# A change to a kernel

A Trainium2 kernel in raw Bass. Each change is traced through the code before it is run; then its result is given, and at the end why.

## The inputs

From the reference program:

~~~python
kernel_name = 'mk_vit_tower_d1_tok_img256_2c0ea5'
~~~

The reference program's inputs, by name, type and shape:

~~~text
x: float32 [4, 64, 512, 64]
L0_tok_W: float32 [256, 1152]
L0_attn_W_qkv: float32 [256, 768]
L0_attn_b_qkv: float32 [768]
L0_attn_W_out: float32 [256, 256]
L0_attn_b_out: float32 [256]
L0_ffn_router_w: float32 [8, 256]
L0_ffn_w1: float32 [8, 256, 256]
L0_ffn_b1: float32 [8, 256]
L0_ffn_w2: float32 [8, 256, 256]
L0_ffn_b2: float32 [8, 256]
~~~

## The kernel

This version passes the check below. Parts that the changes do not touch are left out, as marked.

~~~python
from contextlib import ExitStack
import concourse.bass as bass
from concourse import mybir
F32 = mybir.dt.float32
F32R = mybir.dt.float32r
F16 = mybir.dt.float16
I32 = mybir.dt.int32
U32 = mybir.dt.uint32
ALU = mybir.AluOpType
ACT = mybir.ActivationFunctionType
AX = mybir.AxisListType
ds = bass.ds
P = 128
B, C, T, V = 4, 64, 512, 64
D = 256
E = 8
PATCH, STRIDE = 16, 8
NPATCH = T // STRIDE
NT = V * NPATCH
TILES = NT // P
ALL = B * TILES
CHUNK_TILES = 4
CHUNKS = TILES // CHUNK_TILES
CT = CHUNK_TILES * P
KC = C * PATCH // P
ROWS = CT // V * STRIDE // 2 + STRIDE // 2
XC = ROWS * V
XQ = XC // 4
DC = D // P
FREQ = [(0, f) for f in range(PATCH // 2 + 1)] + [(1, f) for f in range(1, PATCH // 2)]
KW = len(FREQ) * C // P
WS = 64.0
KS = 256.0
EPS_LN, EPS_DIV, EPS_NORM = 1e-5, 1e-7, 1e-12
BLOCK = 256
NBLOCKS = 2 * (B * NT // BLOCK + E - 1)
LIST_BLOCKS = B * NT // BLOCK
CAP = B * NT + BLOCK
LISTS = 2 * E
XR = 2 * D + 8
RING = 12
TR = 6
LEAD = TILES + 8
HA = 8
STEPS = ALL + LEAD + 13
SETS = [(0, NBLOCKS // 2), (NBLOCKS // 2, NBLOCKS // 2)]
LATE_COUNT = STEPS - 4
YR = 6
SETUP_LOADS = 16
UC = 3
assert sum(n for _, n in SETS) == NBLOCKS and (SETS[0][1] - E + 1) * BLOCK >= B * NT and YR == 2 * UC
assert LATE_COUNT == ALL + LEAD + 9
def build(nc, a, out):
    ctx = ExitStack()
    with ctx:
        def sb(name, shape, dt, of=ctx):
            return of.enter_context(nc.sbuf_tensor(name, shape, dt))
        def sem(name):
            return ctx.enter_context(nc.semaphore(name))
        xs_rows = [nc.dram_tensor(f"xs_rows{x}", (E * CAP, XR // 2), F32, kind="Internal").ap() for x in range(2)]
        h_rows = nc.dram_tensor("h_rows", (B * NT, D), F32, kind="Internal").ap()
# ... lines 62 to 113 left out
        before = sb("before", [P, LISTS], F16)
# ... lines 115 to 123 left out
        gate = sb("gate", [P, YR, 2], F32)
# ... lines 125 to 182 left out
        xT = [xT_all[:, n] for n in range(UC)]
# ... lines 184 to 187 left out
        def tail(rows, x, dt=F32):
            return rows[:, :, 2 * D:XR].bitcast(dt)[:, :, x]
        def turned(x, d, t, n=1):
            at = t % LEAD * P
            return xnT[:, x, d, at:at + n * P]
        bank = [ctx.enter_context(nc.psum_tensor(f"bank{n}", [P, 512], F32)) for n in range(8)]
        def half(n, s):
            return bank[n][:, D * s:D * s + D]
        logits_at = bank[4][:, 0:4 * E]
# ... lines 197 to 217 left out
        kx_kept, kx_turned, kxT_kept = sem("kx_kept"), sem("kx_turned"), sem("kxT_kept")
        norms_made, norms_rooted, m_summed, m_ready = (
            sem("norms_made"), sem("norms_rooted"), sem("m_summed"), sem("m_ready"))
        p2_made, p1_made, q_rooted = sem("p2_made"), sem("p1_made"), sem("q_rooted")
        p2_used, p1_used, r_q_made = sem("p2_used"), sem("p1_used"), sem("r_q_made")
        var2_made, sd2_made, rstd2_made = sem("var2_made"), sem("sd2_made"), sem("rstd2_made")
# ... lines 224 to 227 left out
        sel_made, ranks_made, slots_made, before_made = (
            sem("sel_made"), sem("ranks_made"), sem("slots_made"), sem("before_made"))
        ranks_read = sem("ranks_read")
        stage_in = [sem(f"stage_in{n}") for n in range(3)]
        w_hi_made, w_lo_made = sem("w_hi_made"), sem("w_lo_made")
        counts_made, blocks_made = sem("counts_made"), sem("blocks_made")
        spare_in, pads_made, pads_stored = sem("spare_in"), sem("pads_made"), sem("pads_stored")
        xg_in = [sem(f"xg_in{n}") for n in range(UC)]
        xg_turned, xT_made = sem("xg_turned"), sem("xT_made")
        up_made, gelu_made, g_split = sem("up_made"), sem("gelu_made"), sem("g_split")
        down_made, y_made = sem("down_made"), sem("y_made")
        rows_summed, base_made = sem("rows_summed"), sem("base_made")
        y_stored = [sem(f"y_stored{n}") for n in range(UC)]
        tanh_made, gates_made = sem("tanh_made"), sem("gates_made")
        def all_meet(eng, k):
            settled(eng)
            eng.drain().then_inc(phase_end, 1)
            eng.wait_ge(phase_end, 5 * k)
            settled(eng)
        def settled(eng):
            eng.sem_inc(waited, 1)
        def three(eng, o, hi, lo, w_hi, w_lo, first, last, free=False):
            eng.matmul(o, hi, w_hi, start=first, stop=False, skip_group_check=free)
            eng.matmul(o, lo, w_hi, start=False, stop=False, skip_group_check=free)
            return eng.matmul(o, hi, w_lo, start=False, stop=last, skip_group_check=free)
        def before_last(i):
            return 32 * ((i - UC) // UC)
        SLOTS = range(NBLOCKS + 3)
        def second(n):
            return n >= SETS[1][0]
        def pieces_at(s):
            return [j for j in (2 * s, 2 * s + 1) if 0 <= j < 10]
        def chain_at(s):
            b, k = divmod(s - TILES, TILES)
            return (b, k) if s >= TILES and b < B else (None, None)
        ALONE = LEAD - 4
        def turn_at(t):
            return half(7 if t < ALONE else 1, 0)
        LAST = (B - 1) * TILES
        def p2_at(u):
            return half(2 if u >= LAST and u % 2 else 6, 0)
        def p1_at(u):
            return half(3 if u >= LAST and u % 2 else 7, 0)
        def p_free(u):
            return u - 1 if u >= LAST + 2 else u
        def row_tile(t):
            return slice(t * P, t * P + P)
        block = ctx.enter_context(nc.Block())
        @block.sync
        def _(sp):
            def load(o, i):
                sp.dma_start(o, i).then_inc(loaded, 16)
            for t, name in ((ident[:], "ident"), (x_raw[:, 0, 0:P], "tri"), (x_raw[:, 0, 128:256], "coef"),
                            (x_raw[:, 0, 256:320], "pair")):
                sp.dma_start(t, a["c_" + name]).then_inc(coef_loaded, 16)
            sp.dma_start(scr[:, 0:2048].rearrange("p (q d) -> p q d", q=KW), a["w_tok"]).then_inc(w_tok_loaded, 16)
            for name, t in (("pick", pick), ("iota_e", iota_e), ("region0", region0),
                            ("thr", thr), ("upto", upto), ("iota_b", iota_b), ("ids_0", ids_0),
# ... lines 286 to 299 left out
            def load_x(c, q):
                sp.wait_ge(x_hi_done, 4 * (c - 1) + q + 1)
                sp.wait_ge(x_lo_done, 4 * (c - 1) + q + 1)
                sp.dma_start(x_raw[:, q, :], a["x"][c][:, q * XQ:(q + 1) * XQ]).then_inc(x_in[q], 16)
            def spill(t):
                sp.wait_ge(h_kept, t + 1)
                sp.dma_start(h_rows[row_tile(t), :], h_a[:, t % HA, :]).then_inc(h_spilled[t % HA], 16)
            def load_h(t):
                sp.wait_ge(h_spilled[t % HA], 16 * (t // HA) + 16)
                if t >= RING:
                    sp.wait_ge(xn2_made, t - RING + 1)
                sp.dma_start(h_b[:, t % RING, :], h_rows[row_tile(t), :]).then_inc(h_in[t % RING], 16)
# ... lines 312 to 328 left out
            def tiles_landed(ring, each, first, last):
                for t in range(first, last):
                    sp.wait_ge(ring[t % RING], each * (t // RING + 1))
            def store_pads(slot):
                sp.wait_ge(pads_made, 1)
                for l in range(slot * E, slot * E + E):
                    at = sp.value_load(pad_u[0:1, l:l + 1], min_val=0, max_val=E * CAP - BLOCK)
                    sp.dma_start(xs_rows[slot][ds(at, BLOCK), :].rearrange("(h p) d -> p h d", p=P), nothing).then_inc(pads_stored, 16)
                sp.dma_start(xs_rows[slot][E * CAP - BLOCK:E * CAP, :]
                             .rearrange("(h p) d -> p h d", p=P), nothing).then_inc(pads_stored, 16)
            def load_block(n):
# ... lines 340 to 347 left out
                if n >= UC:
                    sp.wait_ge(xg_turned, n - UC + 1)
                    sp.wait_ge(gates_made, n - UC + 1)
                    sp.wait_ge(base_made, min(n - UC + 1, SETS[1][0]))
                settled(sp)
                at = sp.value_load(row_u[0:1, n:n + 1], min_val=0, max_val=E * CAP - BLOCK)
                sp.dma_start(xg32[n % UC].rearrange("p (h d) -> p h d", h=2),
                             xs_rows[int(second(n))][ds(at, BLOCK), :].rearrange("(h p) d -> p h d", p=P)).then_inc(xg_in[n % UC], 16)
            def slot(n):
                if n == 0:
                    load_block(0)
                    load_block(1)
                if n + 2 < NBLOCKS:
                    load_block(n + 2)
                if n == 0:
                    store_pads(1)
# ... lines 364 to 378 left out
            for n in range(UC):
                sp.wait_ge(y_stored[n], 32 * len(range(n, NBLOCKS, UC)))
        @block.tensor
        def _(pe):
# ... lines 383 to 406 left out
            def turn(t):
                pe.wait_ge(xn_made, t + 1)
                if 1 <= t < ALONE:
                    pe.wait_ge(xnT_hi_made, t)
                    pe.wait_ge(xnT_lo_made, t)
                if t >= ALONE:
                    pe.wait_ge(k2_made, t)
                for d in range(DC):
                    mm = pe.transpose(turn_at(t)[:, d * P:d * P + P], xn32[:, t % 2, d * P:d * P + P], ident[:, :])
                mm.then_inc(xn_turned, 1)
            def keys(t):
                pe.wait_ge(xnT_hi_made, t + 1)
                pe.wait_ge(xnT_lo_made, t + 1)
                if t >= 1:
                    pe.wait_ge(k2_made, t)
                o = half(1, 1)
                for d in range(DC):
                    three(pe, o, turned(0, d, t), turned(1, d, t), w_k[:, 0, d, :], w_k[:, 1, d, :], d == 0, False)
                pe.matmul(o, first2[:, :], row_k[:, :], start=False, stop=True).then_inc(k_made, 1)
            def add_kx(t):
                pe.wait_ge(k2_hi_made, t + 1)
                pe.wait_ge(k2_lo_made, t + 1)
                if t % TILES == 0 and t > 0:
                    pe.wait_ge(kx_kept, t // TILES)
                for c in range(DC):
                    hi, lo = [k[:, t % 2, c * P:c * P + P] for k in (k2_hi, k2_lo)]
                    mm = three(pe, bank[2 + c][:, 0:D + 1], hi, lo, xn_hi[:, t % 4, 0:D + 1], xn_lo[:, t % 4, 0:D + 1],
                               t % TILES == 0, t % TILES == TILES - 1, free=True)
                mm.then_inc(kx_added, 1)
            def queries(G):
                if G >= 1:
                    pe.wait_ge(q_rooted, G)
                if G >= 4:
                    pe.wait_ge(ranks_read, G - 3)
                for f in range(DC):
                    for d in range(DC):
                        w_hi, w_lo = [w_q[:, x, d, f * P:f * P + P] for x in range(2)]
                        mm = three(pe, bank[4 + f][:, :], w_hi, w_lo, turned(0, d, 4 * G, 4), turned(1, d, 4 * G, 4),
                                   d == 0, d == 1)
                mm.then_inc(q_made, 1)
            def sum_norms(G):
                pe.wait_ge(q4_split, G + 1)
                pe.wait_ge(q2_made, G + 1)
                if G % CHUNKS == 0:
                    pe.wait_ge(norms_rooted, G // CHUNKS + 1)
                for t in range(4):
                    o = s4_at[:, 2 * t:2 * t + 2]
                    pe.matmul(o, q4_hi[:, t * P:t * P + P], ones_r[:, :], start=True, stop=False)
                    mm = pe.matmul(o, q4_lo[:, t * P:t * P + P], ones_r[:, :], start=False, stop=True)
                mm.then_inc(s4_made, 1)
            def product_2(u):
                b = u // TILES
                if u % TILES == 0:
                    pe.wait_ge(m_ready, b + 1)
                pe.wait_ge(q2_split, u + 1)
                if u >= 1:
                    pe.wait_ge(p2_used, p_free(u))
                for c in range(DC):
                    mm = three(pe, p2_at(u), q2_hi[:, u % 2, c, :], q2_lo[:, u % 2, c, :], m_at[:, b % 2, 0, c, :],
                               m_at[:, b % 2, 1, c, :], c == 0, c == 1)
                mm.then_inc(p2_made, 1)
            def product_1(u):
                if u == 0:
                    pe.wait_ge(xnT_hi_made, ALONE)
                    pe.wait_ge(xnT_lo_made, ALONE)
                if u >= 1:
                    pe.wait_ge(p1_used, p_free(u))
                if u == LAST:
                    pe.wait_ge(kx_kept, B)
                o = p1_at(u)
                for d in range(DC):
                    three(pe, o, turned(0, d, u), turned(1, d, u), w_vo[:, 0, d, :], w_vo[:, 1, d, :], d == 0, False)
                pe.matmul(o, first2[:, :], row_o[:, :], start=False, stop=True).then_inc(p1_made, 1)
# ... lines 480 to 513 left out
            def route(G):
                pe.wait_ge(xn2T_made, 4 * G + 4)
                if G + 3 < ALL // 4:
                    pe.wait_ge(q2_made, G + 4)
                if G >= 1:
                    pe.wait_ge(ranks_read, G)
                for t in range(4 * G, 4 * G + 4):
                    o = logits_at[:, E * (t % 4):E * (t % 4) + E]
                    for d in range(DC):
                        hi, lo = [xn2T[:, t % TR, (2 * x + d) * P:(2 * x + d) * P + P] for x in range(2)]
                        mm = three(pe, o, hi, lo, w_r[:, 0, d, :], w_r[:, 1, d, :], d == 0, d == 1)
                mm.then_inc(logits_made, 1)
            def ranks(G):
                pe.wait_ge(sel_made, G + 1)
                if G >= 1:
                    pe.wait_ge(before_made, G)
                lists = hot[:].rearrange("p t s e -> p t (s e)")
                pe.matmul(ranks_at, earlier[:, :], lists, start=True, stop=False)
                for t in range(3):
                    pe.matmul(ranks_at[:, t + 1:4, :], ones16[:, :], lists[:, t, :].unsqueeze(1).to_broadcast([P, 3 - t, LISTS]),
                              start=False, stop=False)
                pe.matmul(ranks_at, ones16[:, :], before[:, :].unsqueeze(1).to_broadcast([P, 4, LISTS]), start=False, stop=True)\
                  .then_inc(ranks_made, 1)
            def turn_kx(b):
# ... lines 538 to 541 left out
                for c in range(DC):
                    for d in range(DC):
                        mm = pe.transpose(bank[0][:, d * D + c * P:d * D + c * P + P], kxs[:, c, d * P:d * P + P], ident[:, :])
                mm.then_inc(kx_turned, 1)
                pe.wait_ge(k4_added, (b + 1) * TILES)
# ... lines 547 to 551 left out
            def sum_m(b):
                pe.wait_ge(kxT_kept, b + 1)
                pe.wait_ge(h_kept, min(b * TILES + TILES + 8, ALL))
                if b >= 1:
                    pe.wait_ge(xn2T_made, (b + 1) * TILES - LEAD + 2)
                for c in range(DC):
                    for d in range(DC):
                        mm = pe.matmul(half(0, c), kxT[:, d * D + c * P:d * D + c * P + P], w_vo32[:, d, :],
                                       start=d == 0, stop=d == 1)
                mm.then_inc(m_summed, 1)
            def count(o, chunks):
                pe.wait_ge(before_made, chunks)
                pe.matmul(o[:, 0:LISTS], ones16[:, :], before[:, :], start=True, stop=True).then_inc(counts_made, 1)
            def turn_block(n):
                if n == 0:
                    pe.wait_ge(m_ready, B)
                if n >= 1:
                    pe.wait_ge(xT_made, n)
                pe.wait_ge(xg_in[n % UC], 16 * (n // UC) + 16)
                o = bank[0][:, :].bitcast(F16)
                for hh in range(2):
                    for x in range(4):
                        mm = pe.transpose(o[:, x * BLOCK + hh * P:x * BLOCK + hh * P + P],
                                          xg[n % UC][:, hh, x * P:x * P + P], ident16[:, :])
                mm.then_inc(xg_turned, 1)
            def expert(n):
                return pe.value_load(blk_e[0:1, n:n + 1], min_val=0, max_val=E - 1)
            def up(n, e):
                if n == 0:
                    pe.wait_ge(w_lo_made, 10)
                    pe.wait_ge(xn2T_made, ALL)
                    pe.wait_ge(p2_used, ALL)
                    pe.wait_ge(p1_used, ALL)
                pe.wait_ge(xT_made, n + 1)
                if n >= 2:
                    pe.wait_ge(gelu_made, n - 1)
                for f in range(DC):
                    for d in range(DC):
                        w_hi, w_lo = [w_1[:, x, ds(e, 1), d, f * P:f * P + P].rearrange("p o n -> p (o n)")
                                      for x in range(2)]
                        mm = three(pe, half(1 + n % 2, f), w_hi, w_lo, xT[n % UC][:, d, :], xT[n % UC][:, 2 + d, :],
                                   d == 0, d == 1)
                mm.then_inc(up_made, 1)
            def down(n, e):
                pe.wait_ge(g_split, n + 1)
                if n >= 1:
                    pe.wait_ge(y_made, n)
                for hh in range(2):
                    o = half(3, hh)
                    for f in range(DC):
                        hi, lo = [x[n % UC][:, f * BLOCK + hh * P:f * BLOCK + hh * P + P] for x in (g_hi, g_lo)]
                        w_hi, w_lo = [w_2[:, x, ds(e, 1), f, :].rearrange("p o n -> p (o n)") for x in range(2)]
                        three(pe, o, hi, lo, w_hi, w_lo, f == 0, False)
                    mm = pe.matmul(o, first2[:, :], row_2[:, ds(e, 1), :].rearrange("p o n -> p (o n)"),
                                   start=False, stop=True)
                mm.then_inc(down_made, 1)
            expert_of = {}
            def slot(n):
                if n < NBLOCKS:
                    turn_block(n)
                if 0 <= n - 1 < NBLOCKS:
                    expert_of[n - 1] = expert(n - 1)
                    up(n - 1, expert_of[n - 1])
                if 0 <= n - 2 < NBLOCKS:
                    down(n - 2, expert_of[n - 2])
            for s in range(STEPS):
# ... lines 618 to 655 left out
        def _(act):
            def w_tok_high(j):
                act.wait_ge(w_made, j + 1)
                for k in (2 * j, 2 * j + 1):
                    ins = act.activation(w_tok[:, 0, k, :], half(j, k % 2), ACT.Copy)
                ins.then_inc(w_kept, 1)
            w_tok_high(0)
            w_tok_high(1)
            for q in range(4):
                act.wait_ge(x_in[q], 16)
                act.activation(x_hi[:, 0, q * XQ:(q + 1) * XQ], x_raw[:, q, :], ACT.Copy).then_inc(x_hi_done, 1)
            w_tok_high(2)
            w_tok_high(3)
            act.wait_ge(w_made, KC // 2 + 2)
            act.activation(w_vo32[:], bank[4][:, :].rearrange("p (c n) -> p c n", c=DC), ACT.Copy)
            act.activation(bvo[:], half(5, 0), ACT.Copy).then_inc(w_kept, 1)
            all_meet(act, 1)
            def normalise(t):
                act.wait_ge(rstd_made, t // 4 + 1)
                if t >= 2:
                    act.wait_ge(xn_turned, t - 1)
                    act.wait_ge(xn_lo_made, t - 1)
                if t >= 4:
                    act.wait_ge(kx_added, t - 3)
                settled(act)
                act.activation(xn32[:, t % 2, :], h_a[:, t % HA, :], ACT.Identity, scale=rstd[:, t % 4:t % 4 + 1],
                               bias=norm_by[:, t % 4:t % 4 + 1]).then_inc(xn_made, 1)
                act.wait_ge(xn_made, t + 1)
                act.activation(xn_hi[:, t % 4, 0:D], xn32[:, t % 2, :], ACT.Copy).then_inc(xn_hi_made, 1)
            def keys_high(t):
                act.wait_ge(k_scaled, t + 1)
                if t >= 2:
                    act.wait_ge(kx_added, t - 1)
                act.activation(k2_hi[:, t % 2, :], k2[:, t % 2, :], ACT.Copy, scale=k_scale[:, t % 2:t % 2 + 1])\
                   .then_inc(k2_hi_made, 1)
            def fourth_keys(t):
                if t >= 2:
                    act.wait_ge(k4_added, t - 1)
                act.activation(k4[:, t % 2, :], k2[:, t % 2, :], ACT.Square, scale=k_scale[:, t % 2:t % 2 + 1])\
                   .then_inc(k4_made, 1)
            def x_high(c, q):
                act.wait_ge(x_in[q], 16 * c + 16)
                if c >= 2:
                    act.wait_ge(h_made, 4 * (c - 1))
                act.activation(x_hi[:, c % 2, q * XQ:(q + 1) * XQ], x_raw[:, q, :], ACT.Copy).then_inc(x_hi_done, 1)
            def keep_h(g):
                act.wait_ge(h_made, g + 1)
                if g >= LEAD + 6:
                    act.wait_ge(xn2_turned, g - LEAD - 5)
                if g >= HA:
                    act.wait_ge(h_spilled[g % HA], 16 * (g // HA))
                act.activation(h_a[:, g % HA, :], half(0, 0), ACT.Copy).then_inc(h_kept, 1)
            def xnT_high(t):
                act.wait_ge(xn_turned, t + 1)
                if t >= LEAD:
                    act.wait_ge(p1_made, t - LEAD + 1)
                at = t % LEAD * P
                act.activation(xnT[:, 0, :, at:at + P], turn_at(t).rearrange("p (c t) -> p c t", c=DC), ACT.Copy)\
                   .then_inc(xnT_hi_made, 1)
            def square_keys(t):
                act.wait_ge(k_made, t + 1)
                if t >= 2:
                    act.wait_ge(k2_lo_made, t - 1)
                act.activation(k2[:, t % 2, :], half(1, 1), ACT.Square, scale=1.0 / WS, accum_out=k2s[:, t % 2:t % 2 + 1])\
                   .then_inc(k2_made, 1)
            def squares(G):
                act.wait_ge(q_made, G + 1)
                if G >= 2:
                    act.wait_ge(q2_split, 4 * (G - 1))
                for f in range(DC):
                    ins = act.activation(q2[:, G % 2, f, :], bank[4 + f][:, :], ACT.Square, scale=1.0 / WS,
                                         bias=col_q[:, f:f + 1])
                ins.then_inc(q2_made, 1)
            def fourth_powers(G):
                act.wait_ge(q2_made, G + 1)
                if G >= 1:
                    act.wait_ge(q4_summed, G)
                if G % CHUNKS == 1:
                    act.wait_ge(m_ready, G // CHUNKS + 1)
                act.activation(q4[:].rearrange("p c t -> p (c t)"), q2[:, G % 2].rearrange("p c t -> p (c t)"), ACT.Square)\
                   .then_inc(q4_made, 1)
            def q4_high(G):
                act.wait_ge(q4_summed, G + 1)
                if G >= 1:
                    act.wait_ge(s4_made, G)
                act.activation(q4_hi[:], q4s[:], ACT.Copy).then_inc(q4_hi_made, 1)
            def q2_high(u):
                act.wait_ge(q2_made, u // 4 + 1)
                if u >= 2:
                    act.wait_ge(p2_made, u - 1)
                at = u % 4 * P
                act.activation(q2_hi[:, u % 2], q2[:, u // 4 % 2, :, at:at + P], ACT.Copy).then_inc(q2_hi_made, 1)
            def root_norms(G):
                act.wait_ge(s4_made, G + 1)
                if G >= 1:
                    act.wait_ge(r_q_made, G)
                act.activation(q_n[:, :], s4_at[:, 0:8:2], ACT.Sqrt).then_inc(q_rooted, 1)
            def normalise_2(t):
                s = t % 4
                act.wait_ge(rstd2_made, t // 4 + 1)
                if t >= 2:
                    act.wait_ge(xn2_lo_made, t - 1)
                settled(act)
                act.activation(xn2_32[:, t % 2, :], h_b[:, t % RING, :], ACT.Identity, scale=rstd2[:, s:s + 1],
                               bias=norm_by2[:, s:s + 1]).then_inc(xn2_made, 1)
            def finish_rows(t):
                act.wait_ge(xn2_made, t + 1)
                if t >= RING:
                    act.wait_ge(rows_stored[t % RING], 32 * (t // RING))
                act.activation(xrow[:, t % RING, 0:D], xn2_32[:, t % 2, :], ACT.Copy).then_inc(xn2_hi_made, 1)
            def keep_turned(t):
                act.wait_ge(xn2_turned, t + 1)
                if t >= TR:
                    act.wait_ge(logits_made, (t - TR) // 4 + 1)
                act.activation(xn2T[:, t % TR, :], half(0, 1).bitcast(F16), ACT.Copy).then_inc(xn2T_made, 1)
            def weights_high(j):
                act.wait_ge(stage_in[j % 3], 16 * (j // 3) + 16)
                w, e = (w_1, w_2)[j % 2], (j - 2) // 2 * 2
                act.activation(w[:, 0, e:e + 2].rearrange("p e c d -> p (e c d)"), stage[j % 3], ACT.Copy, scale=WS)\
                   .then_inc(w_hi_made, 1)
            def gelu(n):
                e = act.value_load(blk_e[0:1, n:n + 1], min_val=0, max_val=E - 1)
                act.wait_ge(up_made, n + 1)
                if n >= UC:
                    act.wait_ge(g_split, n - UC + 1)
                for f in range(DC):
                    ins = act.activation(g32[n % UC][:, f * BLOCK:f * BLOCK + BLOCK], half(1 + n % 2, f), ACT.Gelu,
                                         scale=1.0 / WS, bias=col_1[:, ds(e, 1), f:f + 1].rearrange("p o n -> p (o n)"))
                ins.then_inc(gelu_made, 1)
            def tanh(n):
                act.wait_ge(xg_in[n % UC], 16 * (n // UC) + 16)
                if n >= YR:
                    act.wait_ge(gates_made, n - YR + 1)
                act.activation(tanh_g[:, n % YR, :], tail(xg[n % UC], 0), ACT.Tanh, scale=0.5 / WS).then_inc(tanh_made, 1)
            def keep_y(n):
                act.wait_ge(down_made, n + 1)
                act.wait_ge(gates_made, n + 1)
                if n >= YR:
                    act.wait_ge(y_stored[n % UC], before_last(n))
                for hh in range(2):
                    ins = act.activation(y[n % YR][:, hh * D:hh * D + D], half(3, hh), ACT.Copy,
                                         scale=gate[:, n % YR, hh:hh + 1])
                ins.then_inc(y_made, 1)
            def base(n):
                r = n % YR
                act.wait_ge(rows_summed, n + 1)
                for hh in range(2):
                    o = y[r][:, hh * D:hh * D + D]
                    ins = act.activation(o, o, ACT.Identity, scale=tail(xg[n % UC], 2)[:, hh:hh + 1],
                                         bias=tail(xg[n % UC], 3)[:, hh:hh + 1])
                ins.then_inc(base_made, 1)
            def slot(n):
                if n == 1:
                    act.wait_ge(blocks_made, 1)
                    settled(act)
                if n == SETS[1][0] + 1:
                    act.wait_ge(blocks_made, 2)
                    settled(act)
                if 0 <= n - 1 < NBLOCKS:
                    gelu(n - 1)
                if n < NBLOCKS:
                    tanh(n)
                if 0 <= n - 1 < SETS[1][0]:
                    base(n - 1)
                if SETS[1][0] <= n - 2 < NBLOCKS:
                    keep_y(n - 2)
            for s in range(STEPS):
                u = s - LEAD
                if 0 <= u - 5 < ALL:
                    normalise_2(u - 5)
                if 0 <= s - 6 < ALL:
                    keys_high(s - 6)
                if 0 <= s - 4 < ALL:
                    normalise(s - 4)
                if 0 <= s - 6 < ALL:
                    fourth_keys(s - 6)
# ... lines 832 to 864 left out
                if k == 6:
                    act.wait_ge(kx_turned, b + 1)
                    act.wait_ge(q4_summed, b * CHUNKS + 1)
                    act.activation(kxT[:], bank[0][:, :], ACT.Copy).then_inc(kxT_kept, 1)
                    act.wait_ge(norms_made, b + 1)
                    act.activation(minv[:, 0, :], norms_at[:, 0:4:2], ACT.Sqrt).then_inc(norms_rooted, 1)
                for j in pieces_at(s - ALL - 9):
                    if j >= 2:
# ... lines 873 to 877 left out
        def _(dve):
# ... lines 879 to 902 left out
            for c in range(DC):
                ins = dve.tensor_copy(scr[:, 5652 + c * P:5652 + c * P + P], bv_col[:, 2 + c:3 + c].to_broadcast([P, P]))
            ins.then_inc(coef_made, 1)
            dve.tensor_scalar(first2[:, :], ones16[:, :], pick[:, 0:1], None, ALU.mult)
            dve.drain()
# ... lines 908 to 930 left out
            def split(hi, lo, x):
                dve.drain()
                dve.tensor_copy(hi, x)
                dve.drain()
                dve.tensor_tensor(lo, x, hi, ALU.subtract)
            def rows(o, x, hi, lo):
                split(hi, lo, x)
                dve.drain()
                dve.tensor_scalar(o, hi, pick[:, 0:1], None, ALU.mult)
                dve.drain()
                dve.scalar_tensor_tensor(out=o, in0=lo, scalar=pick[:, 1:2], in1=o, op0=ALU.mult, op1=ALU.add)
# ... lines 942 to 947 left out
            def w_tok_low(j):
                dve.wait_ge(w_kept, j + 1)
                for k in (2 * j, 2 * j + 1):
                    dve.tensor_tensor(w_tok[:, 1, k, :], half(j, k % 2), w_tok[:, 0, k, :].bitcast(F32), ALU.subtract)
# ... lines 952 to 968 left out
            def variances(mv, st, made):
                dve.drain()
                for s in range(4):
                    ins = dve.bn_aggr(mv[:, s, :], st[:, s, :])
                ins.then_inc(made, 1)
            def scales(sd, rstd, norm_by, mv, rooted, value, made):
                dve.wait_ge(rooted, value)
                dve.reciprocal(rstd[:, :], sd[:, :])
                dve.drain()
                dve.scalar_tensor_tensor(out=norm_by[:, :], in0=mv[:, :, 0], scalar=-1.0, in1=rstd[:, :],
                                         op0=ALU.mult, op1=ALU.mult).then_inc(made, 1)
            def scales_back(G):
                dve.wait_ge(sd2_made, G + 1)
                dve.tensor_scalar(back2[:, G % 2, :, 0], sd2[:, :], 1.0, None, ALU.add)
                dve.tensor_copy(back2[:, G % 2, :, 1], mv2[:, :, 0])
            def xn_low(t):
                dve.wait_ge(xn_hi_made, t + 1)
                dve.tensor_tensor(xn_lo[:, t % 4, 0:D], xn32[:, t % 2, :], xn_hi[:, t % 4, 0:D], ALU.subtract)\
                   .then_inc(xn_lo_made, 1)
            def k2_low(t):
                dve.wait_ge(k2_hi_made, t + 1)
                dve.scalar_tensor_tensor(out=k2_lo[:, t % 2, :], in0=k2[:, t % 2, :], scalar=k_scale[:, t % 2:t % 2 + 1],
                                         in1=k2_hi[:, t % 2, :], op0=ALU.mult, op1=ALU.subtract).then_inc(k2_lo_made, 1)
            def x_low(c, q):
                dve.wait_ge(x_hi_done, 4 * c + q + 1)
                dve.tensor_tensor(x_lo[:, c % 2, q * XQ:(q + 1) * XQ], x_raw[:, q, :],
                                  x_hi[:, c % 2, q * XQ:(q + 1) * XQ].bitcast(F32), ALU.subtract).then_inc(x_lo_done, 1)
            def h_stats(g):
                dve.wait_ge(h_kept, g + 1)
                settled(dve)
                dve.bn_stats(st[:, g % 4, :], h_a[:, g % HA, :])
            def xnT_low(t):
                dve.wait_ge(xnT_hi_made, t + 1)
                at = t % LEAD * P
                dve.tensor_tensor(xnT[:, 1, :, at:at + P], turn_at(t).rearrange("p (c t) -> p c t", c=DC),
                                  xnT[:, 0, :, at:at + P], ALU.subtract).then_inc(xnT_lo_made, 1)
            def key_scale(t):
                s = t % 2
                dve.wait_ge(k2_made, t + 1)
                dve.tensor_scalar(k_eps[:, :], k2s[:, s:s + 1], EPS_DIV, 1.0 / KS, ALU.add, ALU.mult)
                dve.drain()
                if t >= 2:
                    dve.wait_ge(k4_made, t - 1)
                dve.reciprocal(k_scale[:, s:s + 1], k_eps[:, :]).then_inc(k_scaled, 1)
            def keep_kx(b):
                dve.wait_ge(kx_added, (b + 1) * TILES)
                if b >= 1:
                    dve.wait_ge(kx_turned, b)
                settled(dve)
                for c in range(DC):
                    ins = dve.tensor_copy(kxs[:, c, :], bank[2 + c][:, 0:D + 1])
                ins.then_inc(kx_kept, 1)
            def sum_q4(G):
                dve.wait_ge(q4_made, G + 1)
                dve.tensor_tensor(q4s[:], q4[:, 0, :], q4[:, 1, :], ALU.add).then_inc(q4_summed, 1)
            def q4_low(G):
                dve.wait_ge(q4_hi_made, G + 1)
                dve.tensor_tensor(q4_lo[:], q4s[:], q4_hi[:].bitcast(F32), ALU.subtract).then_inc(q4_split, 1)
            def q2_low(u):
                dve.wait_ge(q2_hi_made, u + 1)
                at = u % 4 * P
                dve.tensor_tensor(q2_lo[:, u % 2], q2[:, u // 4 % 2, :, at:at + P], q2_hi[:, u % 2].bitcast(F32),
                                  ALU.subtract).then_inc(q2_split, 1)
            def invert_norms(b):
                dve.wait_ge(norms_rooted, b + 1)
                dve.tensor_scalar(minv[:, 1, :], minv[:, 0, :], 1.0 / KS, EPS_NORM, ALU.mult, ALU.max)
                dve.drain()
                dve.reciprocal(minv[:, 0, :], minv[:, 1, :])
                dve.drain()
                dve.tensor_scalar(minv[:, 1, :], minv[:, 0, :], 1.0 / (KS * float(NT) ** 0.5), None, ALU.mult)
            def make_m(b):
# ... lines 1040 to 1047 left out
                for c in range(DC):
                    ins = dve.scalar_tensor_tensor(out=m_at[:, b % 2, 1, c, :], in0=m32[:, c, :], scalar=minv[:, 1, c:c + 1],
                                                   in1=m_at[:, b % 2, 0, c, :].bitcast(F32), op0=ALU.mult, op1=ALU.subtract)
                ins.then_inc(m_ready, 1)
            def add_attention(u):
                hi_ = h_b[:, u % RING, :]
# ... lines 1054 to 1066 left out
            def scales_of_queries(G):
                dve.wait_ge(q_rooted, G + 1)
                dve.tensor_scalar(q_guard[:, :], q_n[:, :], EPS_NORM * EPS_DIV, None, ALU.max)
                dve.drain()
                dve.reciprocal(r_q[:, :], q_guard[:, :]).then_inc(r_q_made, 1)
            def xn2_low(t):
                dve.wait_ge(xn2_hi_made, t + 1)
                dve.tensor_tensor(xrow[:, t % RING, D:2 * D], xn2_32[:, t % 2, :], xrow[:, t % RING, 0:D], ALU.subtract)\
                   .then_inc(xn2_lo_made, 1)
            def choose(G):
# ... lines 1077 to 1083 left out
                for s in range(4):
                    ins = dve.max_index(top_i[:, s, :], top[:, s, :], logits_at[:, E * s:E * s + E])
                ins.then_inc(logits_read, 1)
                dve.tensor_tensor(tail(rows, 0), top[:, :, 0], top[:, :, 1], ALU.subtract)
                dve.tensor_copy(tail(rows, 1, U32), ids_f[:, :])
# ... lines 1089 to 1097 left out
            def read_ranks(G):
                dve.wait_ge(ranks_made, G + 1)
                dve.tensor_tensor(pos[:, :, :], ranks_at, region0[:, :].unsqueeze(1).to_broadcast([P, 4, LISTS]), ALU.add)\
                   .then_inc(ranks_read, 1)
# ... lines 1102 to 1114 left out
            def weights_low(j):
                w, e = (w_1, w_2)[j % 2], (j - 2) // 2 * 2
                dve.wait_ge(w_hi_made, j - 1)
                dve.scalar_tensor_tensor(out=w[:, 1, e:e + 2].rearrange("p e c d -> p (e c d)"), in0=stage[j % 3], scalar=WS,
                                         in1=w[:, 0, e:e + 2].rearrange("p e c d -> p (e c d)"),
                                         op0=ALU.mult, op1=ALU.subtract).then_inc(w_lo_made, 1)
            def biases_down(j):
                hi, lo = [g[:].rearrange("p n d -> p (n d)")[:, 0:4 * D] for g in (g_hi_all, g_lo_all)]
                dve.wait_ge(stage_in[j % 3], 16 * (j // 3) + 16)
                dve.tensor_scalar(stage[j % 3], stage[j % 3], WS, None, ALU.mult)
                rows(row_2[:, j * 4:j * 4 + 4, :].rearrange("p e d -> p (e d)"), stage[j % 3], hi, lo)
                dve.drain().then_inc(w_lo_made, 1)
            def keep_counts(o):
                dve.wait_ge(counts_made, 1)
                settled(dve)
                dve.tensor_copy(cnt[:, :, 0:E], o[:, 0:LISTS].rearrange("p (s e) -> p s e", s=2))
                dve.drain()
                dve.tensor_tensor(pad_u[:, :].rearrange("p (s e) -> p s e", s=2), cnt[:, :, 0:E],
                                  region0[:, :].rearrange("p (s e) -> p s e", s=2), ALU.add).then_inc(pads_made, 1)
# ... lines 1134 to 1147 left out
            N = SETS[0][1]
            ge, ge_by = [ge_all[:, n, :].rearrange("p (n e) -> p n e", e=E) for n in range(2)]
            row0, n_valid = [per_block_all[:, n, :] for n in range(2)]
            def per_block(o, by):
                dve.drain()
                dve.tensor_tensor(ge_by, ge, by.unsqueeze(1).to_broadcast([P, N, E]), ALU.mult)
                dve.drain()
                dve.tensor_reduce(o, ge_by, AX.X, ALU.add)
            def block_rows(k):
                now = slice(k * N, k * N + N)
                dve.tensor_tensor(ge, iota_b[:, :].unsqueeze(2).to_broadcast([P, N, E]),
                                  cum[:, :].unsqueeze(1).to_broadcast([P, N, E]), ALU.is_ge)
                per_block(row0, adj[:, 0, :])
                dve.drain()
                dve.scalar_tensor_tensor(out=row0, in0=iota_b[:, :], scalar=float(BLOCK), in1=row0, op0=ALU.mult, op1=ALU.add)
                dve.tensor_reduce(b_e[:, now], ge, AX.X, ALU.add)
                dve.drain()
                dve.tensor_scalar(row_u[:, now], row0, float(E * CAP - BLOCK), None, ALU.min)
                dve.tensor_scalar(blk_e[:, now], b_e[:, now], float(E - 1), None, ALU.min)
                dve.drain().then_inc(blocks_made, 1)
# ... lines 1168 to 1178 left out
                dve.drain()
                dve.tensor_scalar(mask[:, now, :], valid, -1.0, None, ALU.mult)
                dve.tensor_scalar(invalid, valid, -1.0, 1.0, ALU.mult, ALU.add)
                if k == 0:
                    dve.wait_ge(spare_in, 16)
                dve.drain()
                dve.tensor_tensor(spare_u[:, now, :], invalid, spare[:, now, :], ALU.mult)
                dve.drain()
            def turned_block(n):
                dve.wait_ge(xg_turned, n + 1)
                if n >= UC:
                    dve.wait_ge(up_made, n - UC + 1)
                dve.tensor_copy(xT[n % UC].rearrange("p c t -> p (c t)"), bank[0][:, :].bitcast(F16)).then_inc(xT_made, 1)
            def split_g(n):
                s = n % UC
                dve.wait_ge(gelu_made, n + 1)
                if n >= UC:
                    dve.wait_ge(down_made, n - UC + 1)
                dve.tensor_copy(g_hi[s], g32[s])
                dve.drain()
                dve.tensor_tensor(g_lo[s], g32[s], g_hi[s], ALU.subtract).then_inc(g_split, 1)
            def gates(n):
                s, r = n % UC, n % YR
                if n >= YR:
                    dve.wait_ge(y_stored[s], before_last(n))
                dve.wait_ge(tanh_made, n + 1)
                dve.tensor_scalar(gate[:, r, :], tanh_g[:, r, :], (-0.5 if second(n) else 0.5) / WS, 0.5 / WS, ALU.mult, ALU.add)
                dve.tensor_tensor(kept_id[:, :], tail(xg[s], 1, U32), mask[:, n, :].bitcast(U32), ALU.bitwise_and)
                dve.drain()
                dve.tensor_tensor(row_at[:, r, :], kept_id[:, :], spare_u[:, n, :], ALU.bitwise_or).then_inc(gates_made, 1)
            def sum_rows(n):
                x = xg[n % UC]
                dve.tensor_tensor(y[n % YR].rearrange("p (h d) -> p h d", h=2), x[:, :, 0:D], x[:, :, D:2 * D], ALU.add)\
                   .then_inc(rows_summed, 1)
            def add_expert(n):
                r = n % YR
                dve.wait_ge(base_made, n + 1)
                dve.wait_ge(down_made, n + 1)
                for hh in range(2):
                    o = y[r][:, hh * D:hh * D + D]
                    ins = dve.scalar_tensor_tensor(out=o, in0=half(3, hh), scalar=gate[:, r, hh:hh + 1], in1=o,
                                                   op0=ALU.mult, op1=ALU.add)
                ins.then_inc(y_made, 1)
            def slot(n):
                if n < NBLOCKS:
                    turned_block(n)
                if 0 <= n - 1 < NBLOCKS:
                    split_g(n - 1)
                if n < NBLOCKS:
                    gates(n)
                if n < SETS[1][0]:
                    sum_rows(n)
                if 0 <= n - 2 < SETS[1][0]:
                    add_expert(n - 2)
                if n == 4:
                    block_counts(1)
                if n == 8:
                    block_rows(1)
                if n == 12:
                    block_masks(1)
            for s in range(STEPS):
                u = s - LEAD
                b, k = chain_at(s)
                if k == 6:
# ... lines 1243 to 1249 left out
                if s == LATE_COUNT + 1:
                    dve.memset(nothing, 0.0)
                    dve.wait_ge(kx_added, ALL)
                    dve.wait_ge(k4_added, ALL)
                    keep_counts(bank[7])
                    block_counts(0)
                    block_rows(0)
# ... lines 1257 to 1304 left out
                for j in pieces_at(s - ALL - 9):
                    if j >= 2:
                        weights_low(j)
                    else:
                        biases_down(j)
            for n in SLOTS:
# ... lines 1311 to 1313 left out
        def _(pool):
            all_meet(pool, 1)
            def add_k4(t):
                p = t // TILES % 2
                pool.wait_ge(k4_made, t + 1)
                if t % TILES == 0:
                    if t >= 2 * TILES:
                        pool.wait_ge(norms_made, t // TILES - 1)
                    settled(pool)
                    pool.tensor_copy(k4acc[:, p, :], k4[:, t % 2, :]).then_inc(k4_added, 1)
                else:
                    pool.wait_ge(k4_added, t)
                    settled(pool)
                    pool.tensor_tensor(k4acc[:, p, :], k4acc[:, p, :], k4[:, t % 2, :], ALU.add).then_inc(k4_added, 1)
            def scatter(t):
                pool.wait_ge(slots_made, t // 4 + 1)
                settled(pool)
                for x in range(2):
                    pool.indirect_dma_start(xs_rows[x], bass.IndirectOffsetOnAxis(slot_u[:, t // 4 % 2, t % 4, x:x + 1], 0),
                                            xrow[:, t % RING, :].bitcast(F32), None).then_inc(rows_stored[t % RING], 16)
            def add_block(n):
                r = n % YR
                pool.wait_ge(y_made, n + 1)
                if n == SETS[1][0]:
                    for x in range(UC):
                        pool.wait_ge(y_stored[x], 32 * len(range(x, n, UC)))
                elif n >= UC:
                    pool.wait_ge(y_stored[n % UC], 32 * (n // UC))
                settled(pool)
                for hh in range(2):
                    pool.indirect_dma_start(out, bass.IndirectOffsetOnAxis(row_at[:, r, hh:hh + 1], 0),
                                            y[r][:, hh * D:hh * D + D], None,
                                            compute_op=ALU.add if second(n) else ALU.bypass)\
                        .then_inc(y_stored[n % UC], 16)
            for s in range(STEPS):
                u = s - LEAD
# ... lines 1350 to 1353 left out
            for n in SLOTS[3:]:
                add_block(n - 3)
            all_meet(pool, 2)
def kernel(x, L0_tok_W, L0_attn_W_qkv, L0_attn_b_qkv, L0_attn_W_out, L0_attn_b_out, L0_ffn_router_w,
           L0_ffn_w1, L0_ffn_b1, L0_ffn_w2, L0_ffn_b2):
# ... lines 1359 to 1361 left out
    def cols(w, n):
        return w.reshape(n, P, -1).transpose(1, 0, 2)
    x = np.asarray(x)
    xp = np.pad(x, ((0, 0), (0, 0), (0, PATCH - STRIDE), (0, 0)), mode="edge")
# ... lines 1366 to 1414 left out
    ins = {k: nc.dram_tensor(k + "_in", v.shape, F32, kind="ExternalInput").ap() for k, v in arrays.items()}
    out = nc.dram_tensor("out", (B * NT + UC * BLOCK, D), F32, kind="ExternalOutput").ap()
# ... lines 1417 to 1421 left out
~~~

## The check

Each version is built for the chip and then run in the instruction-level simulator with its race detector on. The run must end, and the outputs must be finite and agree with the reference within bounds. A version can fail by a data race, a semaphore race, a deadlock, NaN or inf, wrong values, a read of memory that it has not written, or a refusal by the build. The simulator fills memory that was never written with NaN and refuses most reads of bytes that still belong to an earlier tile.

## Change 1, to the kernel above

~~~diff
--- before.py
+++ after.py
@@ -237,6 +237,7 @@
         up_made, gelu_made, g_split = sem("up_made"), sem("gelu_made"), sem("g_split")
         down_made, y_made = sem("down_made"), sem("y_made")
         rows_summed, base_made = sem("rows_summed"), sem("base_made")
+        y2_made, xT2_made = sem("y2_made"), sem("xT2_made")
         y_stored = [sem(f"y_stored{n}") for n in range(UC)]
         tanh_made, gates_made = sem("tanh_made"), sem("gates_made")
         def all_meet(eng, k):
@@ -270,6 +271,20 @@
             return half(3 if u >= LAST and u % 2 else 7, 0)
         def p_free(u):
             return u - 1 if u >= LAST + 2 else u
+        def y_ready(eng, n):
+            if second(n):
+                eng.wait_ge(y2_made, n - SETS[1][0] + 1)
+            else:
+                eng.wait_ge(y_made, n + 1)
+        def xT_ready(eng, n):
+            if second(n):
+                eng.wait_ge(xT2_made, n - SETS[1][0] + 1)
+            else:
+                eng.wait_ge(xT_made, n + 1)
+        def block_turn_at(n):
+            return bank[5 * (n % 2)][:, :].bitcast(F16)
+        def down_at(n, hh):
+            return half(3 * (1 + n % 2), hh)
         def row_tile(t):
             return slice(t * P, t * P + P)
         block = ctx.enter_context(nc.Block())
@@ -565,10 +580,13 @@
             def turn_block(n):
                 if n == 0:
                     pe.wait_ge(m_ready, B)
-                if n >= 1:
-                    pe.wait_ge(xT_made, n)
+                if n == 1:
+                    pe.wait_ge(q_rooted, ALL // 4)
+                    pe.wait_ge(norms_rooted, B)
+                if n >= 2:
+                    xT_ready(pe, n - 2)
                 pe.wait_ge(xg_in[n % UC], 16 * (n // UC) + 16)
-                o = bank[0][:, :].bitcast(F16)
+                o = block_turn_at(n)
                 for hh in range(2):
                     for x in range(4):
                         mm = pe.transpose(o[:, x * BLOCK + hh * P:x * BLOCK + hh * P + P],
@@ -582,7 +600,7 @@
                     pe.wait_ge(xn2T_made, ALL)
                     pe.wait_ge(p2_used, ALL)
                     pe.wait_ge(p1_used, ALL)
-                pe.wait_ge(xT_made, n + 1)
+                xT_ready(pe, n)
                 if n >= 2:
                     pe.wait_ge(gelu_made, n - 1)
                 for f in range(DC):
@@ -594,10 +612,10 @@
                 mm.then_inc(up_made, 1)
             def down(n, e):
                 pe.wait_ge(g_split, n + 1)
-                if n >= 1:
-                    pe.wait_ge(y_made, n)
+                if n >= 2:
+                    y_ready(pe, n - 2)
                 for hh in range(2):
-                    o = half(3, hh)
+                    o = down_at(n, hh)
                     for f in range(DC):
                         hi, lo = [x[n % UC][:, f * BLOCK + hh * P:f * BLOCK + hh * P + P] for x in (g_hi, g_lo)]
                         w_hi, w_lo = [w_2[:, x, ds(e, 1), f, :].rearrange("p o n -> p (o n)") for x in range(2)]
@@ -793,9 +811,14 @@
                 if n >= YR:
                     act.wait_ge(y_stored[n % UC], before_last(n))
                 for hh in range(2):
-                    ins = act.activation(y[n % YR][:, hh * D:hh * D + D], half(3, hh), ACT.Copy,
+                    ins = act.activation(y[n % YR][:, hh * D:hh * D + D], down_at(n, hh), ACT.Copy,
                                          scale=gate[:, n % YR, hh:hh + 1])
-                ins.then_inc(y_made, 1)
+                ins.then_inc(y2_made, 1)
+            def turned_block(n):
+                act.wait_ge(xg_turned, n + 1)
+                if n >= UC:
+                    act.wait_ge(up_made, n - UC + 1)
+                act.activation(xT[n % UC].rearrange("p c t -> p (c t)"), block_turn_at(n), ACT.Copy).then_inc(xT_made, 1)
             def base(n):
                 r = n % YR
                 act.wait_ge(rows_summed, n + 1)
@@ -811,12 +834,14 @@
                 if n == SETS[1][0] + 1:
                     act.wait_ge(blocks_made, 2)
                     settled(act)
+                if n < SETS[1][0]:
+                    turned_block(n)
                 if 0 <= n - 1 < NBLOCKS:
                     gelu(n - 1)
                 if n < NBLOCKS:
                     tanh(n)
-                if 0 <= n - 1 < SETS[1][0]:
-                    base(n - 1)
+                if n < SETS[1][0]:
+                    base(n)
                 if SETS[1][0] <= n - 2 < NBLOCKS:
                     keep_y(n - 2)
             for s in range(STEPS):
@@ -1188,7 +1213,7 @@
                 dve.wait_ge(xg_turned, n + 1)
                 if n >= UC:
                     dve.wait_ge(up_made, n - UC + 1)
-                dve.tensor_copy(xT[n % UC].rearrange("p c t -> p (c t)"), bank[0][:, :].bitcast(F16)).then_inc(xT_made, 1)
+                dve.tensor_copy(xT[n % UC].rearrange("p c t -> p (c t)"), block_turn_at(n)).then_inc(xT2_made, 1)
             def split_g(n):
                 s = n % UC
                 dve.wait_ge(gelu_made, n + 1)
@@ -1208,6 +1233,9 @@
                 dve.tensor_tensor(row_at[:, r, :], kept_id[:, :], spare_u[:, n, :], ALU.bitwise_or).then_inc(gates_made, 1)
             def sum_rows(n):
                 x = xg[n % UC]
+                dve.wait_ge(xg_in[n % UC], 16 * (n // UC) + 16)
+                if n >= YR:
+                    dve.wait_ge(y_stored[n % UC], before_last(n))
                 dve.tensor_tensor(y[n % YR].rearrange("p (h d) -> p h d", h=2), x[:, :, 0:D], x[:, :, D:2 * D], ALU.add)\
                    .then_inc(rows_summed, 1)
             def add_expert(n):
@@ -1216,18 +1244,18 @@
                 dve.wait_ge(down_made, n + 1)
                 for hh in range(2):
                     o = y[r][:, hh * D:hh * D + D]
-                    ins = dve.scalar_tensor_tensor(out=o, in0=half(3, hh), scalar=gate[:, r, hh:hh + 1], in1=o,
+                    ins = dve.scalar_tensor_tensor(out=o, in0=down_at(n, hh), scalar=gate[:, r, hh:hh + 1], in1=o,
                                                    op0=ALU.mult, op1=ALU.add)
                 ins.then_inc(y_made, 1)
             def slot(n):
-                if n < NBLOCKS:
+                if SETS[1][0] <= n < NBLOCKS:
                     turned_block(n)
+                if n < SETS[1][0]:
+                    sum_rows(n)
                 if 0 <= n - 1 < NBLOCKS:
                     split_g(n - 1)
                 if n < NBLOCKS:
                     gates(n)
-                if n < SETS[1][0]:
-                    sum_rows(n)
                 if 0 <= n - 2 < SETS[1][0]:
                     add_expert(n - 2)
                 if n == 4:
@@ -1333,7 +1361,7 @@
                                             xrow[:, t % RING, :].bitcast(F32), None).then_inc(rows_stored[t % RING], 16)
             def add_block(n):
                 r = n % YR
-                pool.wait_ge(y_made, n + 1)
+                y_ready(pool, n)
                 if n == SETS[1][0]:
                     for x in range(UC):
                         pool.wait_ge(y_stored[x], 32 * len(range(x, n, UC)))
~~~

### Trace

1. Hunks in diff order.
 - Two new semaphores, `y2_made` and `xT2_made`.
 - Helpers: `y_ready` and `xT_ready` pick a semaphore by set; `block_turn_at(n)` is bank 0 or 5; `down_at(n, hh)` is bank 3 or 6.
 - PE `turn_block`: waits for `q_rooted` and `norms_rooted` at n = 1, waits on block n-2 in place of n-1, writes bank 0/5.
 - PE `up`: `xT_ready(pe, n)`.
 - PE `down`: waits for y of n-2, writes bank 3/6.
 - ACT: `keep_y` reads `down_at` and increments `y2_made`; new `turned_block` writes `xT` and increments `xT_made`.
 - ACT `slot`: adds `turned_block(n)` for n < 71; `base(n)` replaces `base(n - 1)`.
 - DVE: `turned_block` reads `block_turn_at` and increments `xT2_made`; `sum_rows` gains two waits and moves ahead of `split_g`; `add_expert` reads `down_at`; `turned_block` runs only for n >= 71.
 - Pool: `y_ready(pool, n)`.

2. Constants. TILES = 32, ALL = 128, NBLOCKS = 2 * (64 + 7) = 142, SETS[1][0] = 71, UC = 3, YR = 6, LEAD = 40, STEPS = 181.

3. Do the split semaphores count correctly? `xT_made` comes from ACT for n = 0..70, 71 increments in all. `xT2_made` comes from DVE for n = 71..141. PE `up(70)` waits for `xT_made` 71; `up(71)` waits for `xT2_made` 1; `up(141)` waits for 71, which is the full count. `y_made` comes from DVE `add_expert` for 0..70, and `y2_made` from ACT `keep_y` for 71..141. Pool block 70 waits for `y_made` 71 and block 71 for `y2_made` 1. Each semaphore has one incrementing engine, so no wait can be met by a mixture.

4. Turn banks. Even n uses bank 0, odd n bank 5. `turn_block(2)` overwrites bank 0 after `xT_ready(pe, 0)`, that is `xT_made` >= 1. `turn_block(72)` waits for `xT_made` 71 (block 70, bank 0). `turn_block(73)` waits for `xT2_made` 1 (block 71, bank 5). While ACT or DVE reads block n, PE may turn only n+1, in the other bank. No shared bank remains.

5. Who used bank 5 before block 1? `queries` writes `bank[4 + f]`, read by `squares`; `q_rooted` 32 follows `s4_made` 32, which follows `q2_made` 32, so those reads are over. The places of `s4_at`, `norms_at` and `ranks_at` are left out. `root_norms` is the printed reader of `s4_at`, covered by `q_rooted` 32. The printed ACT Sqrt reads `norms_at`, covered by `norms_rooted` 4. If `ranks_at` is there, its reader `read_ranks` precedes `keep_counts` and `block_rows(0)` on DVE; the row addresses it makes feed block loads, and PE waits for `xg_in[1]`. The visible part of `load_block` does not show the `blocks_made` wait, as `load_block` is partly left out; `value_load(row_u...)` needs it, and its lines are unchanged. Bank 5 closes on that basis.

6. Down banks. 3 * (1 + n % 2) gives 3 for even n and 6 for odd n. Bank 6 held `p2_at`. PE `up(0)` waits for `p2_used` ALL and `p1_used` ALL before any `down`, so banks 6 and 3 are released. Bank 3 also held the kx sums, released by `kx_kept` B in `product_1(LAST)`. `down(2)` waits for `y_made` 1; `down(72)` for `y_made` 71; `down(73)` for `y2_made` 1. The late count uses bank 7 (`keep_counts(bank[7])`) and `up` uses banks 1 and 2. The four pairs are disjoint.

7. Is the two-group use of a down bank sound? Half 0's accumulation ends with `stop=True` before half 1's first matmul sets start. The Trainium skill's PSUM page says that start clears the bits of the whole bank, not its data; a finished group loses nothing. The same holds in bank 6.

8. Ring `xT`, three slots. ACT `turned_block(3)` waits for `up_made` 1, so `up(0)` has read slot 0. At the handover DVE writes slot 71 % 3 = 2, last written by ACT for block 68 and read by `up(68)`; the wait is `up_made` 69, and `up(68)` itself waited for `xT_made` 69. The write-after-write is ordered transitively.

9. ACT operand legality. The copy reads 1024 fp16 values from PSUM and writes 4 * 256 = 1024 to SBUF. ScalarE may read PSUM at any dtype at an aligned address; the copy is exact through fp32. The first write of `xT` now comes from ACT instead of DVE. Where `xT_all` lives is left out; the ACT write is behind `xg_turned`, which is behind the block load and the late DVE results.

10. `sum_rows` lost its implied wait, since DVE `turned_block` used to wait for `xg_turned` first. Is the block landed? The new line `dve.wait_ge(xg_in[n % UC], 16 * (n // UC) + 16)` gives 16 for n = 0..2, 32 for 3, and 384 for n = 70 (70 // 3 = 23). One DMA at a time increments each semaphore, so the full count means landed.

11. `sum_rows` also moved before `gates`, which held the ring wait for `y`. Block 6 writes `y[0]`, last stored for block 0. New wait: `y_stored[0]` >= 32 * ((6 - 3) // 3) = 32, both stores of block 0. For n = 70: `y_stored[1]` >= 32 * 22 = 704, and blocks 1, 4, ..., 64 are 22 blocks. Pool waits for block n-3 before adding to the same semaphore, so partial counts of two blocks do not mix.

12. Is `xg` released too early? `load_block(n + 3)` waits for `xg_turned`, `gates_made` and `base_made` of n. `base(n)` waits for `rows_summed` n+1, so `sum_rows(n)` has read `xg`. `base(n)` reads the tail after `tanh(n)` waited for `xg_in` on ACT. From load 73 on, the cap of 71 on `base_made` covers block 70, and later blocks have no base.

13. Can `base(n)` in slot n create a cycle? ACT slot n runs `turned_block(n)`, `gelu(n-1)`, `tanh(n)`, `base(n)`. DVE slot n runs `sum_rows(n)` first, then `split_g(n-1)` (needs `gelu(n-1)`), `gates(n)` (needs `tanh(n)`), `add_expert(n-2)`. `sum_rows(n)` needs only a load and a store of block n-6, whose y came in DVE slot n-4. PE slot n runs turn n (needs xT of n-2), up n-1 (xT of n-1, gelu of n-3), down n-2 (split in DVE slot n-1, y of n-4 in DVE slot n-2). Every edge points backwards.

14. Handover slots. ACT slot 72 waits for `blocks_made` 2, made in DVE slot 8. DVE slot 71 turns block 71; PE slot 72 runs `up(71)`. PE slot 73 runs `down(71)`; ACT slot 73 runs `keep_y(71)` and raises `y2_made` to 1; PE slot 75 runs `down(73)`, which needs it. `keep_y(71)` needs `y_stored[2]` >= 32 * 22, blocks 2..65, already issued by Pool. `tanh(73)` needs load 73, which needs blocks up to 70. No cycle.

15. `keep_y` and `add_expert` values. Both read `down_at(n, hh)` with the same index as `down(n)`. `add_expert` still waits for `base_made` n+1, so the in-place base scaling has finished. The `gate` it reads was written two slots earlier, with drains in between. Values are unchanged.

16. First write of `y` now needs only `xg_in[0]`, not `xg_turned`. An alias of `y` is in left-out lines. The load depends on the counts, hence on PE `count`, after the routing of all tiles; earlier PE reads finish before it. No printed access contradicts this.

17. Weighing: no count, bank or ring step produced a fault. The riskiest new access is the early `sum_rows` write into `y`, closed by its `y_stored[n % UC]` wait; next is bank 5 at n = 1, closed by `q_rooted`, `norms_rooted` and the load chain. The remaining risk lies in the unprinted placement of buffers. The forecast is a pass.

Verdict before the run: it passes the check (chance of passing: 87 in 100).

### Result

The version passed the check. It also gave the right result on a Trainium2 chip.

## Why change 1 passed

A near version failed with a semaphore race:

~~~text
SemaphoreRace: Activation (I-38765) increments semaphore 221:y_made from 71 to 72 and is not ordered after Pool (I-51810)'s wait for it >= 71, which can be met by DVE (I-48665) (incremented it to 71) and also by this update: on hardware the wait may pass after either.
~~~

From that version to this one (the hunks that bear on the fault; 3 others are left out):

~~~diff
--- before.py
+++ after.py
@@ -238,4 +238,5 @@
         down_made, y_made = sem("down_made"), sem("y_made")
         rows_summed, base_made = sem("rows_summed"), sem("base_made")
+        y2_made, xT2_made = sem("y2_made"), sem("xT2_made")
         y_stored = [sem(f"y_stored{n}") for n in range(UC)]
         tanh_made, gates_made = sem("tanh_made"), sem("gates_made")
@@ -271,4 +272,14 @@
         def p_free(u):
             return u - 1 if u >= LAST + 2 else u
+        def y_ready(eng, n):
+            if second(n):
+                eng.wait_ge(y2_made, n - SETS[1][0] + 1)
+            else:
+                eng.wait_ge(y_made, n + 1)
+        def xT_ready(eng, n):
+            if second(n):
+                eng.wait_ge(xT2_made, n - SETS[1][0] + 1)
+            else:
+                eng.wait_ge(xT_made, n + 1)
         def block_turn_at(n):
             return bank[5 * (n % 2)][:, :].bitcast(F16)
@@ -603,5 +614,5 @@
                 pe.wait_ge(g_split, n + 1)
                 if n >= 2:
-                    pe.wait_ge(y_made, n - 1)
+                    y_ready(pe, n - 2)
                 for hh in range(2):
                     o = down_at(n, hh)
@@ -803,5 +814,5 @@
                     ins = act.activation(y[n % YR][:, hh * D:hh * D + D], down_at(n, hh), ACT.Copy,
                                          scale=gate[:, n % YR, hh:hh + 1])
-                ins.then_inc(y_made, 1)
+                ins.then_inc(y2_made, 1)
             def turned_block(n):
                 act.wait_ge(xg_turned, n + 1)
@@ -1351,5 +1362,5 @@
             def add_block(n):
                 r = n % YR
-                pool.wait_ge(y_made, n + 1)
+                y_ready(pool, n)
                 if n == SETS[1][0]:
                     for x in range(UC):
~~~

The place most easily broken is the handover from block 70 to block 71, where y changes its producer from DVE to Activation. Pool's `add_block(70)` must see y of block 70.

In the near version both engines raised `y_made`. Two down banks let `down(71)` wait only for y of block 69, `y_made` >= 70. `keep_y(71)` then waits for `down_made` 72, `gates_made` 72 and `y_stored[2]` >= 704; DVE's `gates(71)` is in slot 71, while `add_expert(70)` is in slot 72. Nothing puts Activation's increment behind DVE's, so either can supply the 71st count. That is the message: Pool's wait for >= 71 can be met by DVE (I-48665) and by Activation (I-38765).

Before the change, PE's `pe.wait_ge(y_made, n)` in `down(71)` needed all 71 increments of DVE first, so the shared semaphore was ordered.

This version keeps the two banks and writes `ins.then_inc(y2_made, 1)` in `keep_y`. `y_ready` sends blocks 0 to 70 to `y_made` (71 DVE increments) and 71 to 141 to `y2_made` (71 Activation increments). The deciding rule, that no unordered increment may meet a wait in place of another, comes from the message. The version also gave the right result on a chip.

The trace in hindsight. The forecast was right. Step 3 decided it: one incrementing engine per semaphore, and at the handover Pool waits for `y_made` 71, then `y2_made` 1. It did not say what a shared count would break, namely that `down(71)` no longer waits for `add_expert(70)`.

Step 6 is false in "The four pairs are disjoint": there are three pairs, 0/5, 1/2 and 3/6, plus bank 7 alone for the late count. The disjointness stands.

Step 5 rested on left-out placements and on `load_block`; steps 9 and 16 rested on the unprinted places of `xT_all` and y. The pass shows no fault there in the simulated run, and the chip run gave right values.

To carry over. When a second bank relaxes a wait from block n-1 to n-2, check every semaphore raised by two engines across a handover: the removed wait may have been all that ordered their increments, and with a semaphore per producer no wait depends on that order.
